# A change to a kernel

A Trainium2 kernel in raw Bass. Each change is traced through the code before it is run; then its result is given, and at the end why.

## The kernel

This version passes the check below. Parts that the changes do not touch are left out, as marked.

~~~python
from contextlib import ExitStack
import concourse.bass as bass
from concourse import mybir
F32 = mybir.dt.float32
I32 = mybir.dt.int32
ALU = mybir.AluOpType
ACT = mybir.ActivationFunctionType
AX = mybir.AxisListType
P = 128
D = 128
DE = 64
HEADS = 4
GB = 4
# ... lines 14 to 17 left out
ROW = 256
# ... lines 19 to 22 left out
    nb = max(-(-n_edges // (P * GB)), -(-(n_nodes + 1) // (2 * P * GB)))
    return nb, nb * GB * P, 2 * nb * GB * P
class Batch:
    def __init__(self, i, c, span=2):
        self.i, self.c, self.span, self.half, self.slot = i, c, span, c % 2, c % 4
    def count(self, k, n):
        return self.i * (self.span * k) + (self.c * k + n)
    def ring(self, k, n=0):
        return self.i * (self.span // 2 * k) + (self.c // 2 * k + k + n)
    def ring4(self, k, n=0):
        return self.i * (self.span // 4 * k) + (self.c // 4 * k + k + n)
    def batch(self):
        return self.i * self.span + self.c
    def twin(self, h):
        return Batch(self.i, 2 * self.c + h, 2 * self.span)
def skewed(eng, total, lag, step, span=2):
    lo = (lag + 1 + span) // 2 * 2
    hi = lo + max(total - lo, 0) // span * span
    def fixed(n):
        step(lambda behind: Batch(0, n - behind, span) if 0 <= n - behind < total else None)
    for n in range(min(lo, total + lag)):
        fixed(n)
    if hi > lo:
        with eng.Fori(0, (hi - lo) // span, 1) as i:
            for u in range(span):
                step(lambda behind: Batch(i, lo + u - behind, span))
    for n in range(hi, total + lag):
        fixed(n)
def hold(eng, sem, value):
    if not isinstance(value, int) or value > 0:
        eng.wait_ge(sem, value)
class Chain:
    def __init__(self, eng, sem, per_turn=0):
        self.eng, self.sem, self.n, self.per_turn, self.turn = eng, sem, 0, per_turn, None
# ... lines 57 to 89 left out
def program(nc, io, n_nodes, n_edges):
    nb, n_slots, n_rows_nodes = sizes(n_nodes, n_edges)
    n_tiles = nb * GB
    n_rows = n_slots + n_rows_nodes
    rq = n_tiles // 2
    ctx = ExitStack()
    with ctx:
        def sb(name, shape, dt=F32):
            return ctx.enter_context(nc.sbuf_tensor(name, shape, dt))
# ... lines 99 to 109 left out
        ident = sb("ident", [P, P])
        iota = sb("iota", [P, P])
        eps = sb("eps", [P, 1])
        slot_node = sb("slot_node", [P, n_tiles], I32)
        src_row = sb("src_row", [P, n_tiles], I32)
        dst_row = sb("dst_row", [P, n_tiles], I32)
# ... lines 116 to 122 stand in the diff
        beta_turned = sb("beta_turned", [P, 3, P])
        warm = sb("warm", [P, 1])
        w_all = sb("w_all", [P, 3, HEADS, D])
# ... lines 126 to 133 left out
        ew = sb("ew", [P, 3, n_tiles])
# ... lines 135 to 153 left out
        dst_node = sb("dst_node", [P, n_tiles], I32)
        bank = [ctx.enter_context(nc.psum_tensor(f"bank{k}", [P, 512], F32)) for k in range(8)]
        def segments(dve, ch, pe_sem, tr_sem, cnt, what, val):
# ... lines 157 to 189 left out
        def segments_pe(pe, pe_sem, tr_sem, cnt):
            for d in range(2):
                cnt[0] += 1
                pe.wait_ge(pe_sem, cnt[0])
                nc.tensor.transpose(bank[0][0:4, 0:rq], seg_t[:, :], ident[0:rq, 0:rq]).then_inc(tr_sem, 1)
                cnt[0] += 1
                pe.wait_ge(pe_sem, cnt[0])
                nc.tensor.transpose(bank[1][0:rq, 0:4], seg_c[:, :], ident[0:4, 0:4]).then_inc(tr_sem, 1)
        def run_totals(dve, ch, ends_made, turned, n, what, val, in_rows=False):
# ... lines 199 to 224 left out
        def run_totals_pe(pe, ends_made, turned, n, what):
            passed = passed_sum if what == "sum" else passed_max
            pe.wait_ge(ends_made, 2 * n + 1)
# ... lines 228 to 233 stand in the diff
                    return c.enter_context(nc.sbuf_tensor(name, shape, dt))
                di = s("di", [rq, 3, ROW], I32)
                df = s("df", [rq, 3, ROW])
# ... lines 237 to 242 left out
                sr = s("sr", [rq, ROW])
                fl = s("fl", [rq, 4])
                wf = s("wf", [rq, 2, 4])
# ... lines 246 to 263 stand in the diff
                        sp.dma_start(val[:, 0, :], io["w_rows"]).then_inc(loaded, 16)
                        sp.dma_start(w_part[:, :], io["w_part"]).then_inc(loaded, 16)
                        sp.dma_start(pos[:, :], io["pos"][0:rq, :]).then_inc(loaded, 16)
                        sp.dma_start(row_no[:, :], io["row_no"]).then_inc(loaded, 16)
                        sp.dma_start(src_node[:, :], io["src_part"]).then_inc(loaded, 16)
                        sp.dma_start(ident[:, :], io["ident"]).then_inc(loaded, 16)
                        sp.dma_start(iota[:, :], io["iota"]).then_inc(loaded, 16)
                        sp.dma_start(wet[:, :, :], io["L0_gnn_We"].rearrange("l e h -> e l h")).then_inc(loaded, 16)
                        sp.dma_start(bem[:, :, :], io["be_all"]).then_inc(loaded, 16)
                        sp.wait_ge(iotas, 3)
                        sp.dma_start(row_map.rearrange("(p r) f -> p (r f)", p=P),
                                     map_def[:, :, :].rearrange("p r f -> p (r f)")).then_inc(map_out, 16)
                        sp.wait_ge(map_out, 16)
                    @block.gpsimd
                    def _(pool):
                        nr = n_rows_nodes // P
                        nc.gpsimd.memset(map_def[:, :, 1:4], 1.0).then_inc(iotas, 1)
                        nc.gpsimd.iota(map_def[:, :, 0], [[1, nr]], n_slots, nr,
                                       allow_small_or_imprecise_dtypes=True).then_inc(iotas, 1)
# ... lines 283 to 288 stand in the diff
                        pe.wait_ge(loaded, 16 * n_load)
                        for _i in range(2):
                            cnt[0] += 1
                            pe.wait_ge(to_pe, cnt[0])
                            nc.tensor.transpose(bank[2 + _i][0:4, 0:rq], wf[:, _i, :],
                                                ident[0:rq, 0:rq])
                            nc.tensor.transpose(bank[4][0:36, 0:rq], wf_link[:, :],
                                                ident[0:rq, 0:rq]).then_inc(turned, 1)
                        cnt[0] += 1
                        pe.wait_ge(to_pe, cnt[0])
# ... lines 299 to 307 left out
                        segments_pe(pe, to_pe, turned, cnt)
                        cnt[0] += 1
                        pe.wait_ge(to_pe, cnt[0])
                        for k in range(2):
                            for j in range(2):
                                ins = nc.tensor.transpose(bank[2][:, (2 * k + j) * rq:(2 * k + j + 1) * rq],
                                                          seg_f[:, k, j * P:(j + 1) * P], ident[0:rq, 0:rq])
# ... lines 315 to 326 stand in the diff
                        ch = Chain(dve, chain)
                        cnt = [0]
                        st = ch.step
                        dve.wait_ge(loaded, 16 * n_load)
                        st(nc.vector.tensor_copy(df[:, :, :], di[:, :, :]))
                        st(nc.vector.memset(eps[:, :], EPS))
                        st(nc.vector.memset(ones[:, :], 1.0))
# ... lines 334 to 343 left out
                        dve.sem_inc(to_pe, 1)
                        dve.sem_inc(to_pe, 1)
                        cnt[0] += 2
                        dve.wait_ge(turned, cnt[0])
# ... lines 348 to 385 left out
                        dve.sem_inc(to_pe, 1)
                        cnt[0] += 1
                        dve.wait_ge(turned, cnt[0])
# ... lines 389 to 398 left out
                        dve.sem_inc(to_pe, 1)
                        cnt[0] += 1
                        dve.wait_ge(turned, cnt[0])
                        dve.wait_ge(iotas, 3)
                        for k in range(2):
                            st(nc.vector.tensor_scalar(parts(dst_map[:, :, 1 + k]),
                                                       bank[2][:, 2 * k * rq:(2 * k + 2) * rq].rearrange("p (j q) -> p j q", j=2),
# ... lines 406 to 418 stand in the diff
            with ExitStack() as c, Semaphores(nc) as sem:
                ew_sum = c.enter_context(nc.sbuf_tensor("ew_sum", [P, 4], F32))
                chain, roots, to_pe, turned = (sem(x) for x in ("chain", "roots", "to_pe", "turned"))
                deg, pos_deg = node_map[:, :, :, 1:3], node_map[:, :, :, 3]
                coef = [meta[:, :, COEF + k] for k in range(3)]
                with nc.Block() as block:
                    @block.scalar
                    def _(act):
                        act.wait_ge(roots, 1)
                        nc.scalar.sqrt(deg, deg).then_inc(roots, 1)
                    @block.tensor
                    def _(pe):
                        pe.wait_ge(to_pe, 1)
                        nc.tensor.matmul(bank[7][:, 0:3], ones[:, :], ew_sum[:, 0:3], start=True, stop=True)
                        for k in range(3):
                            for j in range(2):
                                ins = nc.tensor.transpose(bank[k][0:rq, j * P:(j + 1) * P],
                                                          ew[:, k, :].rearrange("p (q j) -> p j q", j=2)[:, j, :], ident[:, :])
                        ins.then_inc(turned, 1)
                    @block.vector
                    def _(dve):
# ... lines 440 to 443 left out
                        dve.sem_inc(to_pe, 1)
# ... lines 445 to 464 left out
        def layer_weights(w_first, b_first, beta_col, bias):
            with ExitStack() as c, Semaphores(nc) as sem:
                def s(name, shape, dt=F32):
                    return c.enter_context(nc.sbuf_tensor(name, shape, dt))
# ... lines 469 to 474 left out
                loaded, chain, to_pe, folded, biased, columns, act_chain = (sem(x) for x in (
                    "loaded", "chain", "to_pe", "folded", "biased", "columns", "act_chain"))
                n_load = 12
                with nc.Block() as block:
                    @block.sync
                    def _(sp):
                        sp.dma_start(w_all[:, :, :, :], io["L0_gnn_Wg"].rearrange("l k (h d) -> k l h d", h=HEADS)).then_inc(loaded, 16)
                        for l in range(3):
                            sp.dma_start(att[:, l, :, :, :], io["b_att"][l]).then_inc(loaded, 16)
                        sp.dma_start(beta_col[:, :], io["beta_turned"]).then_inc(loaded, 16)
                        sp.dma_start(bias[:, :, 0, :], io["b_bg"]).then_inc(loaded, 16)
                        sp.dma_start(gamma_w[:, :, :], io["b_gamma"]).then_inc(loaded, 16)
                        sp.dma_start(beta_w[:, :, :], io["b_beta"]).then_inc(loaded, 16)
                        sp.dma_start(first_row[:, :], io["first_row"]).then_inc(loaded, 16)
# ... lines 489 to 494 stand in the diff
                        for l in range(3):
                            nc.tensor.matmul(bank[0][:, l * D:(l + 1) * D], beta_turned[:, l, :], w_mean[:, l, :],
                                             start=True, stop=True)
                            ins = nc.tensor.matmul(bank[1][:, l * HEADS:(l + 1) * HEADS], beta_turned[:, l, :], w_sum[:, l, 0:QUAD:STEP],
                                                   start=True, stop=True)
                        ins.then_inc(folded, 1)
                        pe.wait_ge(biased, 1)
                        for l in range(3):
                            ins = nc.tensor.matmul(bank[2][:, l * HEADS:(l + 1) * HEADS], bias[:, l, 0, :], first_row[:, 0:HEADS],
                                                   start=True, stop=True)
                        ins.then_inc(columns, 1)
                    @block.vector
                    def _(dve):
# ... lines 508 to 510 left out
                        dve.wait_ge(loaded, 16 * n_load)
# ... lines 512 to 530 left out
                        dve.sem_inc(to_pe, 1)
# ... lines 532 to 544 left out
        def node_chain(w_first, b_first, beta_col, bias):
            n_batches = 2 * nb
            with ExitStack() as c, Semaphores(nc) as sem:
                def s(name, shape, dt=F32):
                    return c.enter_context(nc.sbuf_tensor(name, shape, dt))
                def pairs(name):
                    return [s(f"{name}{r}", [P, GB, D]) for r in range(2)]
# ... lines 552 to 564 left out
                turned, ht_made, y_made, squared, dev_made, y_read, rows_made = (
# ... lines 566 to 568 left out
                z_moments, z_inverse, sp_pace, dve_pace = (sem(x) for x in (
                    "z_moments", "z_inverse", "sp_pace", "dve_pace"))
                placed, fetched = (ctx.enter_context(nc.semaphore(f"map_{what}")) for what in ("placed", "fetched"))
# ... lines 572 to 576 left out
                with nc.Block() as block:
# ... lines 578 to 622 left out
                    def _(pool):
                        skip = nc.gpsimd.to_reg(n_rows_nodes - 1)
                        def place(t):
                            nc.gpsimd.indirect_dma_start(
                                out=row_map, out_offset=bass.IndirectOffsetOnAxis(ap=slot_node[:, t:t + 1], axis=0),
                                in_=dst_map[:, t, :], in_offset=None, bounds_check=skip, oob_is_err=False).then_inc(placed, 16)
                        def fetch(t):
                            nc.gpsimd.indirect_dma_start(
                                out=src_map[:, t, :], out_offset=None, in_=row_map,
                                in_offset=bass.IndirectOffsetOnAxis(ap=src_node[:, t:t + 1], axis=0)).then_inc(fetched, 16)
                        def add_rows(l, n):
                            r = n % 4
                            pool.wait_ge(y_read[l], n + 1)
                            pool.wait_ge(rows_made[l], n + 1)
# ... lines 637 to 644 left out
                        for n in range(n_batches + 7):
                            if 7 <= n:
                                add_rows(1, n - 7)
                            if n < n_batches:
                                hold(pool, first_made, n - 2)
                                if n == nb:
                                    pool.wait_ge(placed, 16 * n_tiles)
                                map_step(4 * n)
                            if 4 <= n < n_batches + 4:
# ... lines 654 to 659 stand in the diff
                        def turn_rows(l, b):
                            pe.wait_ge(rows_made[l], b.count(1, 1))
                            hold(pe, ht_made[l], b.count(1, 0))
                            for g in range(GB):
                                ins = nc.tensor.transpose(b_t[l][:, g * P:(g + 1) * P], rows[l][b.slot][:, g, :], ident[:, :])
                            ins.then_inc(turned[l], 1)
                        def product(l, b):
                            pe.wait_ge(ht_made[l], b.count(1, 1))
# ... lines 668 to 674 left out
                        def turn_first(b):
                            pe.wait_ge(ht_made[0], b.count(1, 1))
# ... lines 677 to 680 left out
                        def first_product(b):
                            pe.wait_ge(xt_in[b.slot], b.ring4(16))
# ... lines 683 to 885 left out
        def first_slots(w_first, b_first, beta_col):
            with ExitStack() as c, Semaphores(nc) as sem:
                def pairs(name, shape=(P, GB * P)):
                    return [c.enter_context(nc.sbuf_tensor(f"{name}{r}", list(shape), F32)) for r in range(2)]
                def fours(name):
                    return [c.enter_context(nc.sbuf_tensor(f"{name}{r}", [P, GB * P], F32)) for r in range(4)]
                xt, hidden = pairs("slot_xt"), pairs("slot_hidden")
# ... lines 893 to 910 stand in the diff
                        sp.dma_start(tail_list, dst_row[P - 1:P, :]).then_inc(tails_in, 16)
                        sp.wait_ge(tails_in, 16)
                        for k in range(n_tails):
                            n = min(P, n_tiles - k * P)
                            sp.dma_start(tail_index[0:n, k:k + 1],
                                         tail_list[:, k * P:k * P + n].rearrange("a t -> t a")).then_inc(tails_out, 16)
# ... lines 917 to 927 stand in the diff
                                sp.wait_ge(pick_made, b.count(1, 1))
                                sp.sem_inc(sp_pace, 1)
                                sp.dma_start(turned_batch(picks, b), pick[r][:, :]).then_inc(pick_stored[r], 16)
                            b = at(3)
                            if b:
                                r = b.slot
                                sp.wait_ge(ht_made, b.count(1, 1))
                                sp.sem_inc(sp_pace, 1)
                                sp.dma_start(turned_batch(state_t[0], b), ht[r][:, :]).then_inc(ht_stored[r], 16)
                                sp.wait_ge(pick_t_made, b.count(1, 1))
                                sp.sem_inc(sp_pace, 1)
                                sp.dma_start(turned_batch(picks_t, b), pick_t[r][:, :]).then_inc(pick_t_stored[r], 16)
                            b = at(4)
                            if b:
                                r = b.slot
                                sp.wait_ge(rows_made, b.count(1, 1))
                                sp.sem_inc(sp_pace, 1)
                                sp.dma_start(batch_rows(tables[0].slots, b.batch()), rows[r][:, :]).then_inc(stored[r], 16)
                                sp.wait_ge(sc_out, b.count(1, 1))
                                sp.sem_inc(sp_pace, 1)
                                sp.dma_start(one_batch(self_score, b), scores[b.half][0:P:STEP, :]).then_inc(sc_stored[b.half], 16)
                        skewed(sp, nb, 4, step, 4)
                        for r in range(4):
                            for done in (stored, ht_stored, pick_stored, pick_t_stored):
                                sp.wait_ge(done[r], 16 * ((nb + 3 - r) // 4))
                        for r in range(2):
                            sp.wait_ge(sc_stored[r], 16 * ((nb + 1 - r) // 2))
# ... lines 955 to 985 stand in the diff
                                hold(pe, hidden_made, b.count(1, 0))
                                nc.tensor.matmul(bank[1][:, :], w_first[:, :], xt[b.half][:, :], start=True,
                                                 stop=True).then_inc(h_made, 1)
                                pe.wait_ge(pick_made, b.count(1, 1))
                                hold(pe, pick_t_made, b.count(1, 0))
                                for g in range(GB):
                                    ins = nc.tensor.transpose(bank[4][:, g * P:(g + 1) * P], pick[b.slot][:, g * P:(g + 1) * P], ident[:, :])
                                ins.then_inc(picks_turned, 1)
                            b = at(2)
                            if b:
                                pe.wait_ge(ht_made, b.count(1, 1))
                                hold(pe, rows_made, b.count(1, 0))
                                for g in range(GB):
                                    ins = nc.tensor.transpose(bank[2][:, g * P:(g + 1) * P], ht[b.slot][:, g * P:(g + 1) * P], ident[:, :])
                                ins.then_inc(h_turned, 1)
                                hold(pe, sc_out, b.count(1, 0))
                                for g in range(GB):
                                    ins = nc.tensor.matmul(bank[3][g * QUAD:(g + 1) * QUAD, 0:P], w_sum[:, 0, :],
# ... lines 1004 to 1010 stand in the diff
                            b = at(0)
                            if b:
# ... lines 1013 to 1016 left out
                            if b:
# ... lines 1018 to 1024 left out
                                nc.scalar.activation(ht[b.slot][:, :], hidden[r][:, :], ACT.Identity,
                                                     bias=beta_col[:, 0:1]).then_inc(ht_made, 1)
                                act.wait_ge(picks_turned, b.count(1, 1))
                                hold(act, pick_t_stored[b.slot], b.ring4(16, -16))
                                nc.scalar.copy(pick_t[b.slot][:, :], bank[4][:, :]).then_inc(pick_t_made, 1)
                            b = at(2)
                            if b:
                                act.wait_ge(sc_made, b.count(1, 1))
                                hold(act, sc_stored[b.half], b.ring(16, -16))
                                nc.scalar.copy(scores[b.half][:, :], bank[3][:, 0:P]).then_inc(sc_out, 1)
                        skewed(act, nb, 2, step, 4)
                    @block.vector
                    def _(dve):
                        def step(at):
                            b = at(0)
                            if b:
# ... lines 1041 to 1051 stand in the diff
                                for k in range(GB):
# ... lines 1053 to 1060 stand in the diff
                                hold(dve, stored[b.slot], b.ring4(16, -16))
# ... lines 1062 to 1070 stand in the diff
            with ExitStack() as c, Semaphores(nc) as sem:
                def s(name, shape, dt=F32):
                    return c.enter_context(nc.sbuf_tensor(f"{name}_s{l + 3 * solo}", shape, dt))
                def pairs(name, shape=(P, GB, D)):
                    return [s(f"{name}{r}", list(shape)) for r in range(2)]
# ... lines 1076 to 1079 left out
                scores = pairs("scores", (P, P))
# ... lines 1081 to 1089 left out
                gathered = [ctx.enter_context(nc.semaphore(f"gathered{l + 3 * solo}_{r}")) for r in range(4)]
                tails_in = ctx.enter_context(nc.semaphore(f"tails_in{l + 3 * solo}"))
                spread_made, delta_made, d_turned, dt_made, sig_made, sig_out = (sem(x) for x in (
                    "spread_made", "delta_made", "d_turned", "dt_made", "sig_made", "sig_out"))
                turned, xt_made, h_made, ht_made, h_turned, mid_made, y_made, z_read, z_moments, z_stat, z_dev, z_inverse, z_scaled, z_made = (
                    sem(x) for x in ("turned", "xt_made", "h_made", "ht_made", "h_turned", "mid_made", "y_made", "z_read",
# ... lines 1096 to 1098 left out
                sc_stored = [sem(f"sc_stored{r}") for r in range(2)]
                x_in, mid_stored, z_stored = ([[sem(f"{n}{h}{r}") for r in range(4)] for h in range(2)] for n in (
                    "x_in", "mid_stored", "z_stored"))
                w_in, tails_out, banks_open, sp_pace, dve_pace = (sem(x) for x in ("w_in", "tails_out", "banks_open", "sp_pace", "dve_pace"))
# ... lines 1103 to 1113 left out
                with nc.Block() as block:
                    @block.sync
                    def _(sp):
# ... lines 1117 to 1157 left out
                        if patch:
                            sp.wait_ge(tails_in, 16 * n_tails)
                            tail_rows = tables[l].slots.rearrange("(b p g) d -> b p g d", p=P, g=GB)[:, P - 1, :, :]
                            for k in range(n_tails):
                                lo, hi = k * P // GB, min((k + 1) * P // GB, nb)
# ... lines 1163 to 1218 left out
                    def _(pool):
# ... lines 1220 to 1242 left out
                        if patch:
                            for k in range(n_tails):
                                n = min(P, n_tiles - k * P)
                                nc.gpsimd.indirect_dma_start(
                                    out=tails[k][0:n, :], out_offset=None, in_=tables[l].slots,
                                    in_offset=bass.IndirectOffsetOnAxis(ap=tail_index[0:n, k:k + 1], axis=0)).then_inc(tails_in, 16)
                            pool.wait_ge(tails_out, 16 * n_tails)
                        for b in range(n_part):
                            r = b % 4
                            for g in range(GB):
# ... lines 1253 to 1255 left out
                                nc.gpsimd.indirect_dma_start(
                                    out=src_got[r][:, g, :], out_offset=None, in_=tables[l].rows,
                                    in_offset=bass.IndirectOffsetOnAxis(ap=src_row[:, t:t + 1], axis=0)).then_inc(gathered[r], 16)
# ... lines 1259 to 1599 left out
        def softmax(layer):
            with ExitStack() as c, Semaphores(nc) as sem:
                lr, sr = (c.enter_context(nc.sbuf_tensor(f"{n}_{layer}", [rq, HEADS, ROW], F32)) for n in ("edge_r", "self_r"))
                inverse = c.enter_context(nc.sbuf_tensor(f"inverse_{layer}", [P, 2, 4 * rq], F32))
# ... lines 1604 to 1613 left out
                    def _(sp):
                        for j in range(2):
                            sp.dma_start(sr[:, :, j * P:(j + 1) * P], score_rows(self_score, j)).then_inc(self_in, 16)
                        for j in range(2):
                            sp.dma_start(lr[:, :, j * P:(j + 1) * P], score_rows(edge_score, j)).then_inc(edge_in, 16)
                    @block.gpsimd
                    def _(pool):
                        pool.wait_ge(edge_in, 32)
                        for h in range(HEADS):
                            ins = nc.gpsimd.tensor_tensor(lr[:, h, :], lr[:, h, :], ew_rows[:, layer, :], ALU.add)
                        ins.then_inc(edge_ready, 1)
                    @block.scalar
                    def _(act):
                        act.wait_ge(shift_made, 1)
                        act.wait_ge(self_spread, 1)
                        for h in range(HEADS):
                            ins = nc.scalar.activation(sr[:, h, :], seg_f[:, h, :], ACT.Identity, bias=shift[0:rq, h:h + 1])
                        ins.then_inc(self_ready, 1)
                        act.wait_ge(less_max, 1)
                        nc.scalar.activation(lr[:, :, :], lr[:, :, :], ACT.Exp).then_inc(edge_exp, 1)
                        act.wait_ge(less_max, 2)
                        nc.scalar.activation(sr[:, :, :], sr[:, :, :], ACT.Exp).then_inc(self_exp, 1)
                    @block.tensor
                    def _(pe):
                        for n, what in enumerate(("max", "max", "sum")):
                            run_totals_pe(pe, ends_made, turned, n, what)
                        pe.wait_ge(edge_exp, 1)
                        for h in range(HEADS):
                            for j in range(2):
                                ins = nc.tensor.transpose(bank[2 + h // 2][:, head_columns(h, j)], lr[:, h, j * P:(j + 1) * P],
                                                          ident[0:rq, 0:rq])
                        ins.then_inc(edge_turned, 1)
                        pe.wait_ge(summed, 1)
                        for h in range(HEADS):
                            for j in range(2):
                                ins = nc.tensor.transpose(bank[4 + h // 2][:, head_columns(h, j)], seg_f[:, h, j * P:(j + 1) * P],
                                                          ident[0:rq, 0:rq])
                            if h % 2:
                                ins.then_inc(sum_turned, 1)
# ... lines 1653 to 1703 left out
        def attend(l):
            last = l == 2
            with ExitStack() as c, Semaphores(nc) as sem:
                def s(name, shape, dt=F32):
                    return c.enter_context(nc.sbuf_tensor(f"{name}_m{l}", shape, dt))
                def pairs(name, shape=(P, GB, D)):
                    return [s(f"{name}{r}", list(shape)) for r in range(2)]
# ... lines 1711 to 1713 left out
                part, half_sum, agg = (pairs(n) for n in ("part", "half_sum", "agg"))
# ... lines 1715 to 1723 left out
                sp_pace, dve_pace, tails_zero = (sem(n) for n in ("sp_pace", "dve_pace", "tails_zero"))
# ... lines 1725 to 1817 left out
                    def _(pool):
                        def step(at):
                            b = at(0)
                            if b:
                                r = b.half
                                pool.wait_ge(m_made, b.count(4, 4))
                                nc.gpsimd.tensor_tensor(flat(part[r]), flat(part[r]), flat(half_sum[r]), ALU.add).then_inc(parts_added, 1)
                        def raw_rows(b, tiles):
                            for g in tiles:
                                t = b * GB + g
                                nc.gpsimd.indirect_dma_start(
                                    out=x0[b % 4][:, g, :], out_offset=None, in_=io["x"],
                                    in_offset=bass.IndirectOffsetOnAxis(ap=dst_node[:, t:t + 1], axis=0)).then_inc(x0_in[b % 4], 16)
                        if last:
                            for b in range(nb):
                                r = b % 2
                                if b > 3:
                                    pool.wait_ge(z_read, b - 3)
                                raw_rows(b, (0, 1))
                                pool.wait_ge(m_made, 4 * b + 4)
                                nc.gpsimd.tensor_tensor(flat(part[r]), flat(part[r]), flat(half_sum[r]), ALU.add).then_inc(parts_added, 1)
                                raw_rows(b, (2, 3))
                        else:
                            skewed(pool, nb, 0, step, 4)
# ... lines 1842 to 2142 left out
        def convolve(n, mode, norm, t_in, t_out, t_res, weights, bias_io, nodes=None):
            sage, placing = mode == "sage", t_out is final
            m = 2 if sage else int(mode[3])
            with ExitStack() as c, Semaphores(nc) as sem:
                def s(name, shape, dt=F32):
                    return c.enter_context(nc.sbuf_tensor(f"{name}_c{n}", shape, dt))
                def pairs(name, shape=(P, GB, D)):
                    return [s(f"{name}{r}", list(shape)) for r in range(2)]
# ... lines 2151 to 2156 left out
                gathered = [ctx.enter_context(nc.semaphore(f"gathered_c{n}_{r}")) for r in range(4)]
                placed = [ctx.enter_context(nc.semaphore(f"placed_c{n}_{r}")) for r in range(4)]
                x_in, res_in, stored = ([sem(f"{k}{r}") for r in range(4)] for k in ("x_in", "res_in", "stored"))
                w_in, now_read, own_read, pick_made, summed, scanned, spread, carry_added, own_made, own_added, agg_made = (sem(k) for k in (
# ... lines 2161 to 2163 left out
                sp_pace, dve_pace, pool_pace, tails_zero = (sem(k) for k in ("sp_pace", "dve_pace", "pool_pace", "tails_zero"))
# ... lines 2165 to 2185 left out
                with nc.Block() as block:
# ... lines 2187 to 2254 left out
                    def _(pool):
                        skip = nc.gpsimd.to_reg(n_rows_nodes - 1) if placing else None
                        for b in range(nb + 5):
                            r = b % 4
                            if b < nb:
                                if b > 3:
                                    pool.wait_ge(summed, b - 3)
                                for g in range(GB):
                                    t = b * GB + g
                                    nc.gpsimd.indirect_dma_start(
                                        out=got[r][:, g, :], out_offset=None, in_=t_in.rows,
                                        in_offset=bass.IndirectOffsetOnAxis(ap=src_row[:, t:t + 1], axis=0)).then_inc(gathered[r], 16)
# ... lines 2267 to 2516 left out
                    def _(dve):
# ... lines 2518 to 2631 left out
                                residual(b)
                        if norm:
                            skewed(dve, nb, 4 if sage else 3, step_sage_norm if sage else step_gcn_norm, 4)
# ... lines 2635 to 2640 stand in the diff
            w_first = first.enter_context(nc.sbuf_tensor("w_first", [P, D], F32))
            b_first = first.enter_context(nc.sbuf_tensor("b_first", [P, 2], F32))
            beta_col = first.enter_context(nc.sbuf_tensor("beta_col", [P, 3], F32))
            with ExitStack() as rows_first:
                bias = rows_first.enter_context(nc.sbuf_tensor("bias", [P, 3, GB, D], F32))
# ... lines 2646 to 2651 stand in the diff
        attend(0)
        edge_scores(1, None, (io["L2_gnn_W"], io["b_L2_gnn_b"]), t[5], None, t[6], 0, nb)
        softmax(1)
# ... lines 2655 to 2666 left out
def kernel(**inputs):
# ... lines 2668 to 2673 left out
    nb, n_slots, n_rows_nodes = sizes(n_nodes, n_edges)
    assert n_rows_nodes > n_nodes
    rq, n_tiles = n_slots // ROW, n_slots // P
    def padded(v, n, fill=0):
        w = _np.full((n,) + v.shape[1:], fill, v.dtype)
        w[:v.shape[0]] = v
        return w
    def part(v):
        return _np.ascontiguousarray(_np.moveaxis(v.reshape((n_tiles, P) + v.shape[1:]), 0, 1))
# ... lines 2683 to 2685 left out
    around = _np.full(n_slots + 2, -1, dst.dtype)
    around[1:-1] = dst
    src = padded(a["src"], n_slots)
    w = padded(a["edge_weight"], n_slots)
    e = _np.arange(n_slots)
    row_no = (e // (P * GB) * (P * GB) + e % P * GB + e // P % GB).astype(_np.float32)
    io = {
# ... lines 2693 to 2699 stand in the diff
        "L0_gnn_We": a["L0_gnn_We"], "be_all": wide(a["L0_gnn_be"]),
        "L0_gnn_W0": a["L0_gnn_W0"], "L0_gnn_Wg": a["L0_gnn_Wg"],
        "b_att": _np.stack([wide(_np.stack([a["L0_gnn_att_src"][l], a["L0_gnn_att_dst"][l]])) for l in range(3)]),
        "x_turned": _np.ascontiguousarray(padded(a["x"], n_rows_nodes).reshape(-1, P, GB, D).transpose(0, 3, 2, 1)).reshape(-1, GB * P),
        "b0_turned": _np.ascontiguousarray(a["L0_gnn_b0"].reshape(D, 1)),
        "beta_turned": _np.ascontiguousarray(a["L0_gnn_beta"].T),
# ... lines 2706 to 2722 left out
~~~

## The check

Each version is built for the chip and then run in the instruction-level simulator with its race detector on. The run must end, and the outputs must be finite and agree with the reference within bounds. A version can fail by a data race, a semaphore race, a deadlock, NaN or inf, wrong values, a read of memory that it has not written, or a refusal by the build. The simulator fills memory that was never written with NaN and refuses most reads of bytes that still belong to an earlier tile.

## Change 1, to the kernel above

~~~diff
--- before.py
+++ after.py
@@ -116,7 +116,7 @@
         n_tails = -(-n_tiles // P)
         tail_index = sb("tail_index", [P, n_tails], I32)
         meta = sb("meta", [P, n_tiles, 12])
-        wrow = sb("wrow", [P, 3, DE])
+        w_edge = sb("w_edge", [DE, 3])
         be1 = sb("be1", [P, 3])
         ones = sb("ones", [P, P])
         ew_rows = sb("ew_rows", [rq, 3, ROW])
@@ -228,6 +228,11 @@
             nc.tensor.transpose(bank[0][0:36, 0:rq], ends[:, :], ident[0:rq, 0:rq]).then_inc(turned, 1)
             pe.wait_ge(ends_made, 2 * n + 2)
             nc.tensor.transpose(bank[1][0:rq, 0:36], passed[:, :], ident[0:36, 0:36]).then_inc(turned, 1)
+        def gather_early(lo, hi):
+            for t in range(lo, hi):
+                nc.gpsimd.indirect_dma_start(
+                    out=early_x[:, t, :], out_offset=None, in_=io["x"],
+                    in_offset=bass.IndirectOffsetOnAxis(ap=dst_node[:, t:t + 1], axis=0)).then_inc(gathered_early, 16)
         def edge_structure():
             with ExitStack() as c, Semaphores(nc) as sem:
                 def s(name, shape, dt=F32):
@@ -246,18 +251,16 @@
                 wf_link = s("wf_link", [rq, 36])
                 fb = s("fb", [rq, 4, P])
                 wet = s("wet", [DE, 3, D])
-                wbar = s("wbar", [DE, 3])
-                wb = s("wb", [DE, 3, P])
                 bem = s("bem", [P, 3, D])
                 row_no = s("row_no", [rq, ROW])
                 map_def = s("map_def", [P, n_rows_nodes // P, 4])
                 loaded, chain, to_pe, turned, map_out, iotas = (sem(x) for x in (
                     "loaded", "chain", "to_pe", "turned", "map_out", "iotas"))
-                n_load = 13
+                n_load = 12
                 with nc.Block() as block:
                     @block.sync
                     def _(sp):
-                        sp.dma_start(dst_node[:, :], io["dst_part"]).then_inc(loaded, 16)
+                        sp.dma_start(dst_node[:, :], io["dst_part"]).then_inc(dst_in, 16)
                         v = io["dst3"]
                         for k in range(3):
                             sp.dma_start(di[:, k, :], v[k]).then_inc(loaded, 16)
@@ -283,6 +286,8 @@
                         nc.gpsimd.iota(dst_map[:, :, 0].rearrange("p (b g) -> p b g", g=GB),
                                        [[P * GB, nb], [1, GB]], 0, GB,
                                        allow_small_or_imprecise_dtypes=True).then_inc(iotas, 1)
+                        pool.wait_ge(dst_in, 16)
+                        gather_early(0, early_from[0])
                     @block.tensor
                     def _(pe):
                         cnt = [0]
@@ -315,12 +320,6 @@
                         for j in range(2):
                             ins = nc.tensor.transpose(bank[7][:, j * rq:(j + 1) * rq], seg_f[:, 2, j * P:(j + 1) * P],
                                                       ident[0:rq, 0:rq])
-                        ins.then_inc(turned, 1)
-                        cnt[0] += 1
-                        pe.wait_ge(to_pe, cnt[0])
-                        for k in range(3):
-                            ins = nc.tensor.matmul(bank[3][:, k * DE:(k + 1) * DE], wb[:, k, :],
-                                                   ident[0:DE, 0:DE], start=True, stop=True)
                         ins.then_inc(turned, 1)
                     @block.vector
                     def _(dve):
@@ -406,13 +405,8 @@
                                                        1.0, None, ALU.add))
                         st(nc.vector.memset(dst_map[:, :, 3], 1.0))
                         st(nc.vector.tensor_copy(parts(dst_row[:, :]), bank[7][:, 0:2 * rq].rearrange("p (j q) -> p j q", j=2)))
-                        st(nc.vector.tensor_reduce(wbar[:, :], wet[:, :, :], AX.X, ALU.add))
-                        for k in range(3):
-                            st(nc.vector.tensor_scalar(wb[:, k, :], ones[0:DE, :], wbar[:, k:k + 1], 1.0 / D, ALU.mult, ALU.mult))
-                        dve.sem_inc(to_pe, 1)
-                        cnt[0] += 1
-                        dve.wait_ge(turned, cnt[0])
-                        st(nc.vector.tensor_copy(wrow[:, :, :].rearrange("p a b -> p (a b)"), bank[3][:, 0:3 * DE]))
+                        st(nc.vector.tensor_reduce(w_edge[:, :], wet[:, :, :], AX.X, ALU.add))
+                        st(nc.vector.tensor_scalar(w_edge[:, :], w_edge[:, :], 1.0 / D, None, ALU.mult))
                         st(nc.vector.tensor_reduce(be1[:, :], bem[:, :, :], AX.X, ALU.add))
                         st(nc.vector.tensor_scalar(be1[:, :], be1[:, :], 1.0 / D, None, ALU.mult))
         def coefficients():
@@ -489,6 +483,9 @@
                         sp.dma_start(w_first[:, :], io["L0_gnn_W0"]).then_inc(loaded, 16)
                         sp.dma_start(b_first[:, 0:1], io["b0_turned"]).then_inc(loaded, 16)
                         sp.dma_start(src_node[:, :], io["src_part"]).then_inc(loaded, 16)
+                    @block.gpsimd
+                    def _(pool):
+                        gather_early(early_from[0], early_from[1])
                     @block.tensor
                     def _(pe):
                         pe.wait_ge(to_pe, 1)
@@ -654,6 +651,8 @@
                                 add_rows(0, n - 4)
                             if n < n_batches:
                                 map_step(4 * n + 2)
+                                if early_from[1] + n < early_from[2]:
+                                    gather_early(early_from[1] + n, early_from[1] + n + 1)
                         pool.wait_ge(fetched, 16 * n_tiles)
                     @block.tensor
                     def _(pe):
@@ -893,18 +892,18 @@
                 ht, rows, pick, pick_t = (fours(n) for n in ("slot_ht", "slot_rows", "slot_pick", "slot_pick_t"))
                 x = [c.enter_context(nc.sbuf_tensor(f"slot_x{r}", [P, GB, D], F32)) for r in range(4)]
                 gathered = [ctx.enter_context(nc.semaphore(f"gathered_raw{r}")) for r in range(4)]
-                scores, ea = pairs("slot_scores", (P, P)), pairs("slot_ea", (P, GB, DE))
-                now_key = pairs("now_key", (P, GB))
-                prod = c.enter_context(nc.sbuf_tensor("prod", [P, 3, GB, DE], F32))
-                ewc = c.enter_context(nc.sbuf_tensor("ewc", [P, 3, GB], F32))
+                scores, now_key = pairs("slot_scores", (P, P)), pairs("now_key", (P, GB))
+                ea = [c.enter_context(nc.sbuf_tensor(f"slot_ea{r}", [DE, GB * P], F32)) for r in range(4)]
                 x_turned, xt_made, h_made, hidden_made, ht_made, h_turned, rows_made = (sem(x) for x in (
                     "x_turned", "xt_made", "h_made", "hidden_made", "ht_made", "h_turned", "rows_made"))
                 picks_turned, pick_t_made, tails_in, tails_out = (sem(x) for x in ("picks_turned", "pick_t_made", "tails_in", "tails_out"))
-                sc_made, sc_out, key_read, pick_made, ea_prod, ea_sum, ea_used, sp_pace = (sem(x) for x in (
-                    "sc_made", "sc_out", "key_read", "pick_made", "ea_prod", "ea_sum", "ea_used", "sp_pace"))
+                sc_made, sc_out, key_read, pick_made, ew_made, ew_read, sp_pace = (sem(x) for x in (
+                    "sc_made", "sc_out", "key_read", "pick_made", "ew_made", "ew_read", "sp_pace"))
+                ea_in = [sem(f"ea_in{r}") for r in range(4)]
                 stored, ht_stored, pick_stored, pick_t_stored = ([sem(f"{x}{r}") for r in range(4)] for x in (
                     "stored", "ht_stored", "pick_stored", "pick_t_stored"))
-                sc_stored, ea_in = ([sem(f"{x}{r}") for r in range(2)] for x in ("sc_stored", "ea_in"))
+                sc_stored = [sem(f"sc_stored{r}") for r in range(2)]
+                n_head = early_from[2] // GB
                 with nc.Block() as block:
                     @block.sync
                     def _(sp):
@@ -917,11 +916,11 @@
                         def step(at):
                             b = at(0)
                             if b:
-                                r = b.half
-                                hold(sp, ea_prod, b.count(1, -1))
+                                r = b.slot
+                                hold(sp, ew_made, b.count(1, -3))
                                 sp.sem_inc(sp_pace, 1)
-                                sp.dma_start(ea[r][:, :, :].rearrange("p g e -> p (g e)"),
-                                             io["ea"][:, bass.ds(b.batch() * (GB * DE), GB * DE)]).then_inc(ea_in[r], 16)
+                                v = io["ea_turned"].rearrange("(b f) e -> b f e", f=DE)[bass.ds(b.batch(), 1), :, :]
+                                sp.dma_start(ea[r][:, :], v.rearrange("a f e -> (a f) e")).then_inc(ea_in[r], 16)
                             b = at(2)
                             if b:
                                 r = b.slot
@@ -955,31 +954,40 @@
                         sp.wait_ge(tails_out, 16 * n_tails)
                     @block.gpsimd
                     def _(pool):
-                        for b in range(nb):
+                        for b in range(n_head, nb):
                             r = b % 4
-                            if b > 3:
+                            if b > n_head + 3:
                                 pool.wait_ge(x_turned, b - 3)
                             for g in range(GB):
                                 t = b * GB + g
-                                if b > 5 and g == 1:
-                                    pool.wait_ge(ht_made, b - 4)
-                                elif b > 5 and g == 2:
-                                    pool.wait_ge(rows_made, b - 5)
-                                elif b > 5 and g == 3:
-                                    pool.wait_ge(pick_t_made, b - 4)
                                 nc.gpsimd.indirect_dma_start(
                                     out=x[r][:, g, :], out_offset=None, in_=io["x"],
                                     in_offset=bass.IndirectOffsetOnAxis(ap=dst_node[:, t:t + 1], axis=0)).then_inc(gathered[r], 16)
                     @block.tensor
                     def _(pe):
+                        pe.wait_ge(gathered_early, 16 * early_from[2])
+                        def raw_rows(b):
+                            if b.batch() < n_head:
+                                return early_x[:, b.batch() * GB:(b.batch() + 1) * GB, :]
+                            pe.wait_ge(gathered[b.slot], 64 * ((b.batch() - n_head) // 4 + 1))
+                            return x[b.slot]
+                        def edge_product(b):
+                            pe.wait_ge(ea_in[b.slot], b.ring4(16))
+                            hold(pe, ew_read, b.count(1, -1))
+                            for g in range(GB):
+                                at_g = b.half * 64 + 3 * g
+                                ins = nc.tensor.matmul(bank[5][:, at_g:at_g + 3], ea[b.slot][:, g * P:(g + 1) * P], w_edge[:, :],
+                                                       start=True, stop=True)
+                            ins.then_inc(ew_made, 1)
                         def step(at):
                             b = at(0)
                             if b:
-                                pe.wait_ge(gathered[b.slot], b.ring4(64))
                                 hold(pe, xt_made, b.count(1, 0))
+                                rows_x = raw_rows(b)
                                 for g in range(GB):
-                                    ins = nc.tensor.transpose(bank[0][:, g * P:(g + 1) * P], x[b.slot][:, g, :], ident[:, :])
+                                    ins = nc.tensor.transpose(bank[0][:, g * P:(g + 1) * P], rows_x[:, g, :], ident[:, :])
                                 ins.then_inc(x_turned, 1)
+                                edge_product(b)
                             b = at(1)
                             if b:
                                 pe.wait_ge(xt_made, b.count(1, 1))
@@ -1004,7 +1012,7 @@
                                                            ht[b.slot][:, g * P:(g + 1) * P], start=True, stop=True,
                                                            tile_position=(0, g * QUAD))
                                 ins.then_inc(sc_made, 1)
-                        skewed(pe, nb, 2, step, 4)
+                        skewed(pe, nb, 2, step, 64)
                     @block.scalar
                     def _(act):
                         def step(at):
@@ -1041,11 +1049,6 @@
                                 r = b.half
                                 t = bass.ds(b.batch() * GB, GB)
                                 nc.vector.tensor_copy(now_key[r][:, :], meta[:, t, KEY]).then_inc(key_read, 1)
-                                dve.wait_ge(ea_in[r], b.ring(16))
-                                for k in range(3):
-                                    ins = nc.vector.tensor_tensor(prod[:, k, :, :], ea[r][:, :, :],
-                                                                  wrow[:, k:k + 1, :].to_broadcast([P, GB, DE]), ALU.mult)
-                                ins.then_inc(ea_prod, 1)
                                 dve.wait_ge(key_read, b.count(1, 1))
                                 hold(dve, pick_stored[b.slot], b.ring4(16, -16))
                                 hold(dve, picks_turned, b.count(1, -1))
@@ -1053,8 +1056,6 @@
                                     ins = nc.vector.tensor_scalar(pick[b.slot][:, k * P:(k + 1) * P], iota[:, :], now_key[r][:, k:k + 1],
                                                                   None, ALU.is_equal)
                                 ins.then_inc(pick_made, 1)
-                                dve.wait_ge(ea_prod, b.count(1, 1))
-                                nc.vector.tensor_reduce(ewc[:, :, :], prod[:, :, :, :], AX.X, ALU.add).then_inc(ea_sum, 1)
                             b = at(2)
                             if b:
                                 dve.wait_ge(h_turned, b.count(1, 1))
@@ -1062,9 +1063,9 @@
                                 nc.vector.tensor_copy(rows[b.slot][:, :], bank[2][:, :]).then_inc(rows_made, 1)
                             b = at(0)
                             if b:
-                                dve.wait_ge(ea_sum, b.count(1, 1))
-                                nc.vector.tensor_copy(ew[:, :, bass.ds(b.batch() * GB, GB)], ewc[:, :, :]).then_inc(ea_used, 1)
-                                dve.wait_ge(ea_used, b.count(1, 1))
+                                dve.wait_ge(ew_made, b.count(1, 1))
+                                made = bank[5][:, b.half * 64:b.half * 64 + 3 * GB].rearrange("p (g k) -> p k g", k=3)
+                                nc.vector.tensor_copy(ew[:, :, bass.ds(b.batch() * GB, GB)], made).then_inc(ew_read, 1)
                         skewed(dve, nb, 2, step, 4)
         def edge_scores(l, first, second, t_in, t_mid, t_out, start, end, solo=False):
             n_part, patch = end - start, l and not start
@@ -2635,6 +2636,10 @@
                         else:
                             skewed(dve, nb, 6 if nodes else 2, step_relu, 4)
         t = tables + [final]
+        early_from = (40, 66, 96)
+        raw_early = ExitStack()
+        early_x = raw_early.enter_context(nc.sbuf_tensor("early_x", [P, early_from[2], D], F32))
+        gathered_early, dst_in = (ctx.enter_context(nc.semaphore(x)) for x in ("gathered_early", "dst_in"))
         edge_structure()
         first = ExitStack()
         with first:
@@ -2646,6 +2651,7 @@
                 layer_weights(w_first, b_first, beta_col, bias)
                 node_chain(w_first, b_first, beta_col, bias)
             first_slots(w_first, b_first, beta_col)
+        raw_early.close()
         coefficients()
         edge_scores(0, (io["L1_gnn_W1"], io["c_L1_gnn_b1"]), (io["L1_gnn_W2"], io["b_L1_gnn_b2"]), t[3], t[4], t[5], 0, nb)
         softmax(0)
@@ -2693,7 +2699,7 @@
         "x": padded(a["x"], n_rows_nodes),
         "dst3": _np.stack([around[:-2], around[1:-1], around[2:]]).reshape(3, rq, ROW),
         "w_rows": w.reshape(rq, ROW), "w_part": part(w), "row_no": row_no.reshape(rq, ROW), "src_part": part(src), "dst_part": part(dst),
-        "ea": part(padded(a["edge_attr_64"], n_slots)).reshape(P, n_tiles * DE),
+        "ea_turned": _np.ascontiguousarray(padded(a["edge_attr_64"], n_slots).reshape(nb, P * GB, DE).transpose(0, 2, 1)).reshape(nb * DE, P * GB),
         "ident": _np.eye(P, dtype=_np.float32),
         "iota": wide(_np.arange(P, dtype=_np.float32)),
         "pos": wide(_np.arange(ROW, dtype=_np.float32) % P),
~~~

### Trace

1. The diff, in order.
   - `wrow` becomes `w_edge` [64, 3].
   - New `gather_early` writes `early_x` and increments `gathered_early`.
   - `edge_structure`: `wbar` and `wb` go, `n_load` goes 13 to 12, `dst_node` signals `dst_in`, pool gathers tiles 0–39, and one PE/DVE handshake on bank 3 goes.
   - `layer_weights`: pool gathers tiles 40–65.
   - `node_chain`: pool gathers tiles 66–95, one per trip.
   - `first_slots`: `ea` becomes four [64, 512] buffers. `prod`, `ewc`, `ea_prod`, `ea_sum` and `ea_used` go. New `ew_made` and `ew_read`; bank 5 is used, columns `b.half * 64 + 3 * g`.
   - Its pool starts at batch `n_head` = 24 and loses three pacing waits. PE's span is 64.
   - `early_x` lives from before `edge_structure` until after `first_slots`.
   - `ea_turned` replaces `ea` in the inputs.

2. Is 12 the right load count? There are three `di` loads, then `w_rows`, `w_part`, `pos`, `row_no`, `src_node`, `ident`, `iota`, `wet`, `bem`: 3 + 9 = 12. `pool.wait_ge(dst_in, 16)` stands before the first read of `dst_node`, and the later gathers are on the same engine, after that wait.

3. Does the removed handshake leave counts unequal? PE drops one `cnt[0] += 1`, one wait and one `ins.then_inc(turned, 1)`, while the bank 7 transposes keep theirs. DVE drops `dve.sem_inc(to_pe, 1)`, its count and its wait. Both sides lose exactly one.

4. Is `w_edge` written before use? `tensor_reduce(w_edge, wet, AX.X)` gives [64, 3], then the scale by 1/D, both through `st`. The matmul reads it three blocks later. The operands are lhsT `ea` [64, 128] and rhs [64, 3], giving output [128, 3] in fp32 PSUM, which is legal. `wet` is laid out "e l h", so w_edge[e, l] is the mean over h, as `wbar` with 1/D was.

5. Does `ea_turned` keep the slot order? The old `part` put slot (4b+g)*128+p at partition p, tile 4b+g. The new array has, for batch b, column g*128+p. Slice `g * P:(g + 1) * P` yields the same p and g. The DVE view "p (g k) -> p k g" of 12 columns gives [128, 3, 4], which matches the `ew` slice.

6. Does span 64 work on PE? `rq` is a partition count, so n_tiles <= 256 and nb <= 64. In `skewed`, lo = (2+1+64)//2*2 = 66 and hi = 66, so there is no `Fori`. The first loop runs min(66, nb+2) trips and the last runs none. Every `b.batch()` is a plain integer, so `b.batch() < n_head` is decided in Python. Slots and halves agree with DVE's span of 4.

7. Raw rows. The increments on `gathered_early` total 40+26+30 = 96 DMAs, or 1536, and PE waits for `16 * 96`, so only the full total meets it. The last 30 need n_batches >= 30. The exact nb is set by left-out input sizes, and early tiles need nb >= 24. Batch 24 uses slot 0 with wait 64*1, batch 28 slot 0 with 128. Pool waits `x_turned >= 25` before batch 28, which means batch 24 was turned. Thus a slot's increments never mix.

8. The removed pool waits on `ht_made`, `rows_made` and `pick_t_made` guarded nothing that pool writes. `x` is read only by the transposes that end in `x_turned`.

9. Is an `ea` slot overwritten too soon? SP's `hold(sp, ew_made, b.count(1, -3))` for batch 4 waits for 1, meaning batch 0's product is done, which was slot 0. `ea_in[0]` then goes 16 to 32, and PE waits 16 and 32. This closes.

10. Could the new waits form a cycle? DVE's step n ends with `ew_made >= n+1`, from PE's step n at stage 0. That needs `ew_read >= n-1`, from DVE's step n-2. PE's later stages of step n need `pick_made >= n` and `rows_made >= n-2`, both from DVE's step n-1 or before. No cycle.

11. Removed DVE waits: is `now_key` still safe? The write for batch n meets the read of batch n-2. Between them DVE waits for `key_read >= n` in step n-1, the completion of a copy queued behind that read on a strict FIFO. Closed.

12. Bank 5: who may touch it at the same time? PE writes batch b at columns b.half*64 onward after `hold(pe, ew_read, b.count(1, -1))`, that is `ew_read >= b-1`. DVE reads with `tensor_copy(ew[...], made)` after `ew_made >= b+1`. For b = 5: PE waits for 4, which is met when batches 0–3 are read. Batch 4's read of columns 0–11 need not be done while PE writes columns 64–75.

13. Do the columns save it? The bytes are disjoint, but both lie in bank 5 on all four quadrants. The Trainium skill's PSUM page says that two engines on one bank and quadrant at once collide even at disjoint columns, and that semaphores must guard by bank and quadrant.

14. Does another wait order the pair? Before `edge_product(5)`, PE waits for `xt_made >= 5` (not DVE's bank 5 copy), `ea_in`, and in step 4 `pick_made >= 4`, `ht_made >= 3`, `rows_made >= 2`, `sc_out >= 2`. `pick_made >= 4` is batch 3's pick, in DVE's step 3; `rows_made >= 2` is batch 1's copy, also step 3. DVE's batch 4 read is the last thing in its step 4. None of these follows it. The left-out lines at DVE stage 0 precede that copy, so no unprinted wait there reports its completion.

15. Is overlap likely? In step 4, DVE waits for `h_turned >= 3`, which PE raises at its own step 4 stage 2. DVE then copies 512 columns of bank 2 and goes to bank 5. PE meanwhile issues four score matmuls and four transposes, then `edge_product(5)`. The two arrive at bank 5 close together, and nothing fixes their order. The other printed banks here wait for the previous batch: bank 0 by `xt_made, b.count(1, 0)`, bank 2 by `rows_made, b.count(1, 0)`, bank 3 by `sc_out`. Only bank 5 uses -1.

16. Space: `early_x` takes 96*128*4 = 48 KiB. Too many allocations are left out to form the total. Nested closing order is respected: `first` ends, then `raw_early.close()`.

17. Weighing: the counts, layouts and slot reuse close. The one open place is bank 5, where PE's write of batch b and DVE's read of batch b-1 share a bank and are unordered. The forecast is a PSUM bank conflict in `first_slots`, possible from batch 1 on and repeated at every batch. The remaining doubt is whether the actual timing makes the two meet.

Verdict before the run: it fails with a data race (chance of passing: 36 in 100).

### Result

The version failed with a data race.

~~~text
PsumBankConflict: PSUM bank conflict (core 0): DVE READ(bank5) and the earlier PE WRITE(bank5) both use PSUM bank 5, partitions 0-31, and nothing orders them: the earlier instruction is PE instruction #2791 and engine DVE is only synchronized with PE instructions through #2783.
Prior Instruction I-6118 :  PE Matmult out=[dt.float32@bank5_set+73:[[512, 128], [1, 3]]] in=[dt.float32@w_edge_set:[[3, 64], [1, 3]], dt.float32@slot_ea1_set+384:[[512, 64], [1, 128]]] start_tensor_calc=True stop_tensor_calc=True tile_size=(64, 128) tile_position=(0, 0)  update:S[ew_made_4]++1
Current Instruction I-7864 : DVE TensorCopy wait:S[ew_made_4]>=1 out=[dt.float32@ew_set:[[588, 128], [196, 3], [1, 4]]] in=[dt.float32@bank5_set:[[512, 128], [1, 3], [3, 4]]]  update:S[ew_read_4]++1
  F
~~~

## Trying a fix

Steps 12 to 14 found this fault. PE #2791 writes batch 1's last product at bank 5 column 73 (64 + 9); DVE reads batch 0, knowing PE only through #2783. PE must wait for the previous batch's read before each product.

~~~diff
--- before.py
+++ after.py
@@ -974,5 +974,5 @@
                         def edge_product(b):
                             pe.wait_ge(ea_in[b.slot], b.ring4(16))
-                            hold(pe, ew_read, b.count(1, -1))
+                            hold(pe, ew_read, b.count(1, 0))
                             for g in range(GB):
                                 at_g = b.half * 64 + 3 * g
~~~

With `b.count(1, 0)`, batch b's product follows the read of batch b - 1, and that read already waits for its own product, so both directions in bank 5 are ordered. DVE's step b - 1 needs nothing from PE's step b, so no cycle appears. No space or count changes. The remaining risk is a second fault hidden behind this one, perhaps in the early gathers or the removed pool waits. Chance of passing: 85 in 100.

The patched version passed the check.

The run confirms that the order alone satisfies the check; the patched version was not run on a chip. The patch cures the fault and gives up the overlap of PE's product with DVE's read of the previous batch, so the column split has lost its use. The try's "PE must wait for the previous batch's read" holds only while both halves share bank 5; a bank for each half would do too, if the second bank is free.

## Why change 1 failed

The deciding rule comes from the message and the Trainium skill's PSUM page: two engines on one bank and quadrant need an order, even at disjoint columns.

Before the change, DVE formed these sums itself from `ea` and `wrow` in SBUF, through `prod` and `ewc`, so no PE write and no PSUM bank stood between the load and `ew`.

The PSUM page says that a real overlap raises `PSUM_COLLISION`, with mostly wrong data for a colliding reader, so on a chip the values can come out wrong when the timings meet (not run).

The trace in hindsight. The forecast was right. Steps 12 and 13 decided it, and both hold. Step 14 rightly removed the other printed orderings, but its last sentence is false: no DVE line of `first_slots` is left out, since lines 1041 to 1051, 1053 to 1060 and 1062 on stand in the diff. The left-out lines 1013 to 1016 and 1018 to 1024 belong to ACT. The conclusion does not rest on that sentence. Step 17 named the earliest pair, batch 1 against batch 0, which is the reported one. Its doubt "whether the actual timing makes the two meet" is settled for the check: the message objects that nothing orders the pair. Step 7 left nb open; the printed `ew_set` strides 588 and 196 give 196 tiles, so nb is 49, and 24 head batches fit. The patched version passed, so no second fault stood behind this one in the check.

To carry over. When a change double-buffers PE results inside one PSUM bank, check that PE's wait covers the other half's reader too: disjoint columns do not separate two engines on one bank and quadrant, whereas one bank per half makes a two-batch guard sufficient.
